# A change to a kernel

A Trainium2 kernel in raw Bass. Each change is traced through the code before it is run; then its result is given, and at the end why.

## The kernel

This version passes the check below. Parts that the changes do not touch are left out, as marked.

~~~python
from contextlib import ExitStack
import concourse.bass as bass
from concourse import mybir
ALU = mybir.AluOpType
ACT = mybir.ActivationFunctionType
AX = mybir.AxisListType
F32 = mybir.dt.float32
BF16 = mybir.dt.bfloat16
I32 = mybir.dt.int32
U8 = mybir.dt.uint8
P = 128
EPS = 1e-5
SLOPE = 0.2
BIG = 1.0e30
SKIP = 1.0e6
G = 7
class Tally:
    def __init__(self, eng, sem):
        self.eng, self.sem, self.n = eng, sem, 0
    def of(self, ins):
        ins.then_inc(self.sem, 1)
        self.n += 1
        return ins
    def wait(self, n=None):
        self.eng.wait_ge(self.sem, self.n if n is None else n)
    def step(self, ins):
        self.of(ins)
        self.wait()
def graph_layers(nc, x, src, dst, ea, typ, w_node, b_node, w_edge, b_edge, w_msg, b_msg, w_rel, att_q,
                 att_k, bias, out):
    N, D = x.shape
    E = src.shape[0]
    R = w_rel.shape[1]
    TL = -(-E // P)
    NG = TL // G
    EP = P * TL
    QF, LAST = E // P, E % P
    GD = G * D
    HALVES = ((0, 512), (512, GD))
    SL = TL
    SC = SL // 2
    assert SL == 2 * SC
    FULL, REST = E // SL, E % SL
    assert D == P and TL % G == 0 and NG % 2 == 0 and QF == TL - 1 and 0 < LAST < P
    assert FULL == P - 1 and 0 < REST < SL
    BR = 10
    BC = N // P // BR
    BREM = N - BC * BR * P
    assert BREM <= P and (N // P) % BR == 0
    SLOTS = 3
    K_A = 3
    K_H = [K_A + NG, K_A + NG + 1 + 13]
    K_M = [K_H[0] + 1, K_H[1] + 2]
    K_E = [K_H[1], BC + 1]
    END = NG * (R - 1)
    TURN = [0] + [5 * g - 1 - max(0, g - NG + 3) for g in range(1, NG)]
    HA = 8
    N0 = (TURN[HA - 1] + 4, TURN[NG - 1] + 4)
    PIECES = 8
    STORE = [n + 2 * (PIECES - 1) for n in N0]
    SUMS = [STORE[0] + 5 + 4 * g for g in range(HA)]
    for g in range(HA, NG):
        SUMS.append(max(SUMS[-1] + 4, STORE[1] + 5, (g + 1) * (R - 1) + (4 if g < NG - 1 else 2)))
    SPARE = HA - 1
    SPREAD = [max(STORE[g >= HA], (g + 1) * (R - 1)) for g in range(NG - 1)]
    SPREAD.append(max(STORE[1], SUMS[SPARE]) + 1)
    REFILLS = [g for g in range(NG) if g != SPARE] + [SPARE]
    SLOTS_ALL = SUMS[-1] + 10
    CARRIES = ("keys", "turn", "turn", "max", None, "sum", "whole", None)
    W = 2 * BR + 2 * G
    XD, XS = 2 * BR, 2 * BR + G
    assert 0 < K_E[1] - K_M[1] < NG and SUMS[HA] > STORE[1] + 2
    x1_table = nc.dram_tensor("x1_table", (EP, D), F32).ap()
    h1_table = nc.dram_tensor("h1_table", (EP, D), F32).ap()
    typ_rows = nc.dram_tensor("typ_rows", (TL, P), U8).ap()
    same_rows = nc.dram_tensor("same_rows", (TL, P), U8).ap()
    alpha_rows = nc.dram_tensor("alpha_rows", (TL, P), F32).ap()
    with ExitStack() as ctx:
        def sb(name, shape, dt=F32):
            return ctx.enter_context(nc.sbuf_tensor(name, shape, dt))
        def sem(name):
            return ctx.enter_context(nc.semaphore(name))
        xs = sb("xs", [P, TL, D])
        ys = sb("ys", [P, TL, D])
        xd = sb("xd", [P, TL, D])
        work = sb("work", [P, 2, GD])
        stage = sb("stage", [P, SLOTS * BR * D])
        opT = sb("opT", [P, 2, GD])
        typB = sb("typB", [P, 2, GD], U8)
        sameB = sb("sameB", [P, 2, GD], U8)
        wr = sb("wr", [P, R, D])
        q8c = sb("q8c", [P, TL, R])
        q8r = sb("q8r", [TL, R, P])
        mixed = sb("mixed", [P, 2, P])
        identS = sb("identS", [P, P + 2])
        carryF = sb("carryF", [TL, TL])
        carryB = sb("carryB", [TL, TL])
        relu_row = sb("relu_row", [P, 2, P])
        turn = sb("turn", [P, P + 1])
        far = sb("far", [1, TL])
        hotE = sb("hot_edges", [P, TL, R], U8)
        wqk = sb("wqk", [P, 2, 2 * R])
        qk = sb("qk", [P, 2, 2])
        bcol = sb("bcol", [P, 8])
        first = sb("first", [P, 2])
        tail = sb("tail", [P, 1])
        skip = sb("skip", [P, 1])
        keep = sb("keep", [TL, 2])
        epsc = sb("epsc", [P, 1])
        srcI = sb("srcI", [P, TL], I32)
# ... lines 111 to 124 left out
        ps_y = ctx.enter_context(nc.psum_tensor("ps_y", [P, 2, 1024], F32))
        ps_t = ctx.enter_context(nc.psum_tensor("ps_t", [P, 1024], F32))
        ps_k = ctx.enter_context(nc.psum_tensor("ps_k", [P, 512], F32))
        ps_s = ctx.enter_context(nc.psum_tensor("ps_s", [P, 512], F32))
# ... lines 129 to 137 left out
        def scr(n, width=1):
            return xd[:, S0 + n:S0 + n + width, :].rearrange("p a b -> p (a b)")
# ... lines 140 to 153 left out
        def slot(c):
            b = c % SLOTS
            return stage[:, b * BR * D:(b + 1) * BR * D].rearrange("p (r d) -> p r d", d=D)
        def grp(t, g):
            return t[:, g * G:g * G + G, :]
        def cols_of(t, g):
            return grp(t, g).rearrange("p a b -> p (a b)")
        def grpc(t, g):
            return t[:, g * G:g * G + G]
        def masked(n):
            return work[:, n % 3, :] if n % 3 < 2 else opT[:, 0, :]
        def alpha_home(g):
            return cols_of(xs, SPARE if g == NG - 1 else g)
        def back(t):
            return ps_s[:, t * P:(t + 1) * P] if t < 4 else ps_k[:, (t - 4) * P:(t - 3) * P]
        def wide(ap, n):
            return ap.unsqueeze(2).to_broadcast([ap.shape[0], ap.shape[1], n])
        def mid(ap, n):
            return ap.unsqueeze(1).to_broadcast([ap.shape[0], n, ap.shape[1]])
# ... lines 173 to 197 left out
        f_rows = [sem(f"f_rows{j}") for j in range(3)]
        f_q = [sem(f"f_q{j}") for j in range(2)]; f_qs = [sem(f"f_qs{j}") for j in range(2)]
# ... lines 200 to 222 left out
        BLOCKS = ((0, Q16), (Q16, QF))
        WHOLE = ((0, 112), (112, FULL))
        N_IDX = 4 + 3 + 3 + 3 + 3 + 2
        N_PAR = 15
        block = ctx.enter_context(nc.Block())
        @block.sync
        def _(sp):
            def load_rows(dest, v, s):
                for lo, hi in BLOCKS:
                    sp.dma_start(dest[lo:hi, :], v[lo * P:hi * P].rearrange("(t p) -> t p", p=P)).then_inc(s, 16)
                sp.dma_start(dest[QF:TL, 0:LAST], v[QF * P:E].unsqueeze(0)).then_inc(s, 16)
            def src_spread(g):
                if (g + 1) * GD <= E:
                    sp.dma_start(srcB, src_pad[:, g * GD:(g + 1) * GD].to_broadcast([P, GD])).then_inc(srcB_in, 16)
                    return
                real = E - g * GD
                sp.dma_start(srcB[:, 0:real], src_pad[:, g * GD:E].to_broadcast([P, real])).then_inc(srcB_in, 16)
                sp.dma_start(srcB[:, real:GD], src_pad[:, 0:GD - real].to_broadcast([P, GD - real])).then_inc(srcB_in, 16)
            def same_spread(n):
                g = n % NG
                sp.dma_start(sameB[:, n % 2, :], same_flat[:, g * GD:(g + 1) * GD].to_broadcast([P, GD])).then_inc(sameB_in[n % 2], 16)
            def typ_spread(n):
                g = n % NG
                sp.dma_start(typB[:, n % 2, :], typ_flat[:, g * GD:(g + 1) * GD].to_broadcast([P, GD])).then_inc(typB_in[n % 2], 16)
            def edges(c):
                t0_, t1_ = 2 * c * G, min(2 * (c + 1) * G, QF)
                sp.dma_start(ys[:, t0_:t1_, :], ea[t0_ * P:t1_ * P].rearrange("(t p) d -> p t d", p=P)).then_inc(ea_in[c], 16)
                if t1_ == QF:
                    sp.dma_start(ys[0:LAST, QF, :], ea[QF * P:E]).then_inc(ea_in[c], 16)
                    sp.dma_start(ys[LAST:P, QF, :], ea[0:P - LAST]).then_inc(ea_in[c], 16)
            def bulk_step(k):
                b = (k - 1) % SLOTS
                sp.wait_ge(b_norm2, k)
                sp.dma_start(o_bulk[:, (k - 1) * BR:k * BR, :], slot(b)).then_inc(bulk_out[b], 16)
                if k + SLOTS - 1 > BC:
                    return
                sp.wait_ge(bulk_out[b], 16 * ((k - 1) // SLOTS + 1))
                if k + SLOTS - 1 == BC:
                    sp.dma_start(slot(b)[0:BREM, 0, :], x[BC * BR * P:N]).then_inc(bulk_in[b], 16)
                    return
                c = k + SLOTS - 1
                sp.dma_start(slot(b), x_bulk[:, c * BR:(c + 1) * BR, :]).then_inc(bulk_in[b], 16)
# ... lines 265 to 300 left out
            for g in range(NG + 1):
# ... lines 302 to 309 left out
                if g:
                    sp.wait_ge(f_rows[0], g)
                    sp.dma_start(grp(x1_rows, g - 1), grp(xd, g - 1)).then_inc(tab_out[0][(g - 1) % 2], 16)
                    bulk_step(K_A + g - 1)
                if g == NG - 1:
                    sp.wait_ge(p_ready, 1)
                    sp.dma_start(wr[:], w_rel[0].rearrange("r f g -> f r g")).then_inc(w0_in, 16)
            def alpha_store(j, half):
                sp.wait_ge(s_alpha[j], half + 1)
                if half:
                    for g in range(HA):
                        sp.wait_ge(al_in[g], 16 * (j + 1))
                    sp.dma_start(alpha_rows, lg).then_inc(al_out, 16)
                else:
                    sp.dma_start(alpha_rows[0:HA * G, :], lg[0:HA * G, :]).then_inc(al_out, 16)
                sp.wait_ge(al_out, 16 * (2 * j + half + 1))
            def alpha_spread(j, g):
                if g < NG - 1:
                    sp.wait_ge(m_used[j], (g + 1) * (R - 1))
                else:
                    sp.wait_ge(g_mul[j], SPARE + 1)
                sp.dma_start(alpha_home(g), alpha_flat[:, g * GD:(g + 1) * GD].to_broadcast([P, GD])).then_inc(al_in[g], 16)
            def sums_step(j, g):
                sp.wait_ge(g_scan[j], g + 1)
                n = (1 + j) * NG + g + 2
                if n < 3 * NG:
                    same_spread(n)
            def h1_store(g):
                sp.wait_ge(f_rows[1], g + 1)
                sp.dma_start(grp(h1_rows, g), grp(ys, g)).then_inc(tab_out[1][g % 2], 16)
            for j in range(2):
                for k in range(K_H[j], K_M[j] - 1):
# ... lines 342 to 367 left out
        def _(pool):
# ... lines 369 to 379 left out
            nc.gpsimd.affine_select(out=skip[:], in_=skip[:], compare_op=ALU.is_ge, fill=-BIG,
                                    base=HA * G - 1, pattern=[[0, 1]], channel_multiplier=-1).then_inc(skips, 1)
            nc.gpsimd.affine_select(out=identS[:], in_=identS[:], compare_op=ALU.not_equal, fill=1.0, base=1,
                                    pattern=[[-1, P + 2]], channel_multiplier=1).then_inc(consts, 1)
            def gather(g, buf, table, idx, sems, bound=None, first=None):
                u = g % 2
                if g >= 2:
                    pool.wait_ge(sems[u], 16 * G * (g // 2))
                for t in range(g * G, g * G + G):
                    if first is not None:
                        behind(g, first + t - g * G)
                    extra = {} if bound is None else dict(bounds_check=bound, oob_is_err=False)
                    nc.gpsimd.indirect_dma_start(
                        out=buf[:, t, :], out_offset=None, in_=table,
                        in_offset=bass.IndirectOffsetOnAxis(ap=idx[:, t:t + 1], axis=0), **extra).then_inc(sems[u], 16)
            def behind(g, n):
# ... lines 396 to 424 left out
                elif n == 2 * G - 1:
                    pool.wait_ge(f_q[0], i)
            pool.wait_ge(src_r, 1)
            for g in range(NG):
# ... lines 429 to 443 left out
            for j in range(2):
# ... lines 445 to 447 left out
                for g in range(NG):
                    pool.wait_ge((a_norm, refill)[j], g + 1 if j == 0 else REFILLS.index(g) + 1)
                    gather(g, xs, (x1_table, h1_table)[j], posI, xs_in[j + 1], EP - 1)
            for b in range(SLOTS):
                pool.wait_ge(bulk_out[b], 16 * len(range(b, BC + 1, SLOTS)))
            for g in range(NG):
                pool.wait_ge(f_rows[2], g + 1)
                for t in range(g * G, g * G + G):
                    if g == NG - 1:
                        pool.wait_ge(f_rows[2], t - g * G + NG)
                    nc.gpsimd.indirect_dma_start(
                        out=out, out_offset=bass.IndirectOffsetOnAxis(ap=outI[:, t:t + 1], axis=0),
# ... lines 460 to 462 left out
        def _(pe):
# ... lines 464 to 467 left out
            pe.wait_ge(dst_f, 1)
            pe.transpose(ps_t[:, 512:512 + TL], dstF, identQ)
            pe.transpose(ps_t[:, 512 + P:512 + P + TL], outF, identQ).then_inc(dst_T, 1)
            pe.wait_ge(diag_r, 1)
            pe.matmul(ps_k[0:TL, P:P + 2 * TL], ones[0:TL, 0:TL], diags, start=True, stop=True).then_inc(diag_p, 1)
            pe.wait_ge(par_in, 16 * N_PAR)
            pe.transpose(ps_t[:, 0:P], w_sm[:, 0, :], ident).then_inc(wmT_p, 1)
            for a in range(2 * R):
                mm = pe.transpose(ps_y[:, a // R, a % R * P:(a % R + 1) * P], w_all[:, a, :], ident)
            mm.then_inc(wrT_p, 1)
            pe.wait_ge(wmT_s, 1)
            pe.matmul(ps_t[:, P:2 * P], w_sm[:, 1, :], w_mT, start=True, stop=True)
            pe.matmul(ps_t[:, 2 * P:3 * P], w_sm[:, 2, :], w_mT, start=True, stop=True)
            pe.wait_ge(bsum_r, 1)
            pe.matmul(ps_t[:, 3 * P:3 * P + 1], w_mT, bcol[:, 2:3], start=True, stop=True).then_inc(mix_p, 1)
            uses = [0]
            def carry_product(mat, rhs, n):
                uses[0] += 1
                pe.wait_ge(cy_in, uses[0])
                pe.matmul(ps_s[0:TL, 0:n], mat[:], rhs, start=True, stop=True).then_inc(cy_ps, 1)
            def carry_turn():
                uses[0] += 1
                pe.wait_ge(cy_in, uses[0])
                pe.transpose(ps_s[:, 0:P], turn[:, 0:P], ident).then_inc(cy_ps, 1)
# ... lines 492 to 496 left out
            def turn_group(buf, g):
                pe.wait_ge(a_Ts, turned[0])
                for t in range(g * G, g * G + G):
                    mm = pe.transpose(ps_t[:, (t - g * G) * P:(t - g * G + 1) * P], buf[:, t, :], ident)
                mm.then_inc(a_T, 1)
                turned[0] += 1
            def query_scores(j, g, ready, n):
                pe.wait_ge(ready, n)
                if g:
                    pe.wait_ge(f_qs[j], g)
                for t in range(G):
                    mm = pe.matmul(ps_k[:, 3 * P + t * R:3 * P + (t + 1) * R], ys[:, g * G + t, :], wqk[:, 0, j * R:(j + 1) * R],
                                   start=True, stop=True)
                mm.then_inc(f_q[j], 1)
            def positions(g):
                pe.wait_ge(p_step, g + 1)
                for t in range(G):
                    o = ps_y[:, 1, t * P:t * P + SC + 1]
                    for u in range(2):
                        for w in range(2):
                            mm = pe.matmul(o, stepT[:, u, t * P:(t + 1) * P], colbf[:, w, u, :],
                                           start=(u == w == 0), stop=(u == w == 1))
                mm.then_inc(p_row, 1)
            def turn_xs(g):
                pe.wait_ge(xs_in[0][g % 2], (g // 2 + 1) * (16 * G))
                turn_group(xs, g)
            def messages(g):
                if g % 2 == 0:
                    pe.wait_ge(ea_in[g // 2], 16 if g < NG - 2 else 48)
                turn_group(ys, g)
                pe.wait_ge(a_Ts, turned[0])
                if g:
                    pe.wait_ge(a_ys, g)
                for lo, hi in HALVES:
                    pe.matmul(ps_y[:, 0, lo:hi], m_node, opT[:, 0, lo:hi], start=True, stop=False)
                    mm = pe.matmul(ps_y[:, 0, lo:hi], m_edge, opT[:, 1, lo:hi], start=False, stop=True)
                mm.then_inc(a_msg, 1)
            for a in range(2 * R):
                mm = pe.matmul(ps_k[:, 2 * a:2 * a + 2], wT[:, a, :], qk[:, a // R, :], start=True, stop=True)
            mm.then_inc(wqk_p, 1)
            def rows_scores(g):
                pe.wait_ge(f_rows[0], g + 1)
                turn_group(xd, g)
                pe.wait_ge(x_used, min(g + 2, NG))
                query_scores(0, g, a_Ts, turned[0])
            pe.wait_ge(wrT_s, 1)
            pe.wait_ge(c_r, 1)
            turn_xs(0)
            messages(0)
            positions(0)
            pe.wait_ge(prol_d, 1)
            pe.wait_ge(wqk_s, 1)
            for g in range(NG):
                if g < NG - 1:
                    turn_xs(g + 1)
                if g:
                    pe.wait_ge(x_used, g)
                if g >= 2:
                    pe.wait_ge(f_qs[0], g - 1)
                pe.wait_ge(a_scan, g + 1)
                for t in range(G):
                    mm = pe.transpose(back(t), ys[:, g * G + t, :], ident)
                mm.then_inc(x_T, 1)
                if g < NG - 1:
                    messages(g + 1)
                if g:
                    rows_scores(g - 1)
                if g < NG - 1:
                    positions(g + 1)
            uses[0] += 1
            pe.wait_ge(cy_in, uses[0])
            pe.transpose(ps_s[:, 0:TL], rcp[:], identQ).then_inc(cy_ps, 1)
            rows_scores(NG - 1)
            held = [()]
            def ps_t_free(*until):
                for s_, n in held[0]:
                    pe.wait_ge(s_, n)
                held[0] = until
            def layer(j):
                def turn_rows(g):
                    pe.wait_ge(xs_in[j + 1][g % 2], (g // 2 + 1) * (16 * G))
                    ps_t_free((m_Ts[j], g + 1))
                    for t in range(G):
                        mm = pe.transpose(ps_t[:, t * P:(t + 1) * P], xs[:, g * G + t, :], ident)
                    mm.then_inc(m_T[j], 1)
                def back_rows(g):
                    pe.wait_ge(g_act[j], g + 1)
                    if j == 0:
                        ps_t_free((f_rows[1], g + 1), (f_qs[1], g + 1))
                    else:
                        ps_t_free((last_used, g + 1))
                    for t in range(G):
                        mm = pe.transpose(ps_t[:, t * P:(t + 1) * P], ys[:, g * G + t, :], ident)
                    if j == 0:
                        for t in range(G):
                            mm = pe.matmul(ps_t[:, GD + t * R:GD + (t + 1) * R], ys[:, g * G + t, :], wqk[:, 0, R:2 * R],
                                           start=True, stop=True)
                    mm.then_inc(g_T[j], 1)
                def carry(p):
                    kind = CARRIES[p]
                    if kind == "keys":
                        uses[0] += 1
                        pe.wait_ge(cy_in, uses[0])
                        pe.transpose(ps_s[0:TL, 0:P], kcol, ident).then_inc(cy_ps, 1)
                    elif kind == "turn":
                        carry_turn()
                    elif kind == "max":
                        carry_product(carryB, mx[:, 0:1], 1)
                    elif kind == "sum":
                        carry_product(carryF, fm[:, P - 1:P], 1)
                    elif kind == "whole":
                        carry_product(carryB, rcp[:, 0:1], 1)
                def key_scores(g):
                    pe.wait_ge(m_Ts[j], g + 1)
                    if g:
                        pe.wait_ge(k_c[j], g)
                    for t in range(G):
                        mm = pe.matmul(ps_k[:, t * R:(t + 1) * R], xs[:, g * G + t, :], wqk[:, 1, j * R:(j + 1) * R],
                                       start=True, stop=True)
                    mm.then_inc(k_s[j], 1)
                def product(g, r, n):
                    u = g % 2
                    if r:
                        pe.wait_ge(m_mask[j], n + 1)
                    for lo, hi in HALVES:
                        rows = masked(n)[:, lo:hi] if r else cols_of(xs, g)[:, lo:hi]
                        mm = pe.matmul(ps_y[:, u, lo:hi], wr[:, r, :], rows, start=(r == 0), stop=(r == R - 1))
                    if r:
                        mm.then_inc(m_used[j], 1)
                pe.wait_ge(f_qs[j], NG)
                for r in range(R):
                    mm = pe.transpose(ps_y[0:TL, 1, r * P:(r + 1) * P], q8c[:, :, r], ident)
                mm.then_inc(q_T, 1)
                turn_rows(0)
                pe.wait_ge(w_diff, j + 1)
                for n in range(SLOTS_ALL):
                    g, r = n // (R - 1), n % (R - 1) + 1
                    if n < END:
                        if r == 1:
                            if g == 1:
                                pe.wait_ge(q_used, j + 1)
                                carry_product(carryB, q8r[:, :, 0], R)
                            pe.wait_ge(m_Ts[j], g + 1)
                            if g >= 2:
# ... lines 641 to 643 left out
                    for s in range(NG):
                        if TURN[s] + 2 == n:
                            key_scores(s)
                        if s and TURN[s] == n:
                            turn_rows(s)
                        if SUMS[s] + 2 == n:
                            back_rows(s)
                    for half in range(2):
                        if n in range(N0[half], STORE[half], 2):
                            carry((n - N0[half]) // 2)
                    if n == STORE[1] + 1:
                        uses[0] += 1
                        pe.wait_ge(cy_in, uses[0])
                        pe.matmul(ps_s[:, 0:1], ident[0:TL, HA * G - 1:HA * G].to_broadcast([TL, P]), keep[:, 1:2],
                                  start=True, stop=True).then_inc(cy_ps, 1)
            for j in range(2):
                layer(j)
        @block.scalar
        def _(act):
            a = nc.scalar
            def copy(o, i_):
                return a.activation(o, i_, ACT.Copy)
            def out_of_psum(o, i_, producer, n, done):
                act.wait_ge(producer, n)
                copy(o, i_).then_inc(done, 1)
            act.dma_start(w_sm[:, 0, :], w_msg).then_inc(par_in, 16)
            act.dma_start(w_sm[:, 1, :], w_node).then_inc(par_in, 16)
# ... lines 671 to 680 left out
            act.wait_ge(wmT_p, 1)
            copy(w_mT, ps_t[:, 0:P]).then_inc(wmT_s, 1)
            act.wait_ge(wrT_p, 1)
            copy(wT[:, 0:R, :], ps_y[:, 0, :].rearrange("p (a b) -> p a b", b=P))
            copy(wT[:, R:2 * R, :], ps_y[:, 1, :].rearrange("p (a b) -> p a b", b=P)).then_inc(wrT_s, 1)
            act.wait_ge(mix_p, 1)
            copy(m_node, ps_t[:, P:2 * P]).then_inc(mix_s, 1)
            copy(m_edge, ps_t[:, 2 * P:3 * P]).then_inc(mix_s, 1)
            def root(k, lo, hi):
                h = k % 2
                return a.activation(sd[:, h, lo:hi], df[:, h, lo:hi], ACT.Sqrt, bias=epsc[:, 0:1], scale=1.0 / D)
            def bulk_norm(k, half, rows=range(BR)):
                h, c, done = k % 2, k - half, (b_norm1, b_norm2)[half]
                for r in rows:
                    n = half * BR + r
                    ins = a.activation(slot(c)[:, r, :], slot(c)[:, r, :], ACT.Identity,
                                       bias=nm[:, h, n:n + 1], scale=rs[:, h, n:n + 1])
                if rows[-1] == BR - 1:
                    ins.then_inc(done, 1)
            def bulk_step(k, first=True, second=True):
                act.wait_ge(b_sum, k + 1)
                root(k, 0 if first else BR, 2 * BR if second else BR).then_inc(b_sd, 1)
                act.wait_ge(b_rs, k + 1)
                if first:
                    bulk_norm(k, 0)
                if second:
                    bulk_norm(k, 1)
            def norm_rows(buf, g, h, o, done, each=False):
                for t in range(G):
                    ins = a.activation(buf[:, g * G + t, :], buf[:, g * G + t, :], ACT.Identity,
                                       bias=nm[:, h, o + t:o + t + 1], scale=rs[:, h, o + t:o + t + 1])
                    if each or t == G - 1:
                        ins.then_inc(done, 1)
            def query_scores_out(j, g):
                out_of_psum(grp(q8c, g), ps_k[:, 3 * P:3 * P + G * R].rearrange("p (t r) -> p t r", r=R), f_q[j], g + 1, f_qs[j])
            turned = [0]
            def turned_out(o):
                turned[0] += 1
                out_of_psum(o, ps_t[:, 0:GD], a_T, turned[0], a_Ts)
            def messages_out(g):
                act.wait_ge(a_msg, g + 1)
                a.activation(cols_of(ys, g), ps_y[:, 0, 0:GD], ACT.Identity, bias=bcol[:, 4:5]).then_inc(a_ys, 1)
            act.wait_ge(wqk_p, 1)
            copy(wqk[:], ps_k[:, 0:4 * R].rearrange("p (a c) -> p c a", c=2)).then_inc(wqk_s, 1)
            act.wait_ge(c_r, 1)
            turned_out(opT[:, 0, :])
# ... lines 727 to 734 left out
            for g in range(NG + 1):
# ... lines 736 to 738 left out
                    act.wait_ge(b_rs, k + 1)
                if g == NG:
                    norm_rows(xd, g - 1, h, XD, f_rows[0])
                if g:
                    bulk_norm(k, 0, range(BR // 2))
                if g > 1:
                    query_scores_out(0, g - 2)
                if g < NG - 1:
                    act.wait_ge(a_msg, g + 1)
                    turned_out(opT[:, 0, :])
                if g:
                    bulk_norm(k, 0, range(BR // 2, BR))
                if g < NG - 1:
                    turned_out(opT[:, 1, :])
                if 0 < g < NG:
                    norm_rows(xd, g - 1, h, XD, f_rows[0])
                if g:
                    bulk_norm(k, 1, range(BR // 2))
                if g < NG - 1:
                    messages_out(g + 1)
                if g:
                    turned_out(cols_of(ys, g - 1))
                    bulk_norm(k, 1, range(BR // 2, BR))
                    norm_rows(xs, g - 1, h, XS, a_norm)
                if g < NG:
                    act.wait_ge(b_sum, k + 2)
                    root(k + 1, 0, W).then_inc(b_sd, 1)
            query_scores_out(0, NG - 1)
            for j in range(2):
                def rows_T(g):
                    out_of_psum(cols_of(xs, g), ps_t[:, 0:GD], m_T[j], g + 1, m_Ts[j])
                def keys_out(g):
                    out_of_psum(grp(k8c, g), ps_k[:, 0:G * R].rearrange("p (t r) -> p t r", r=R), k_s[j], g + 1, k_c[j])
                def products_out(g):
                    out_of_psum(cols_of(ys, g), ps_y[:, g % 2, 0:GD], m_used[j], (g + 1) * (R - 1), m_ys[j])
                for k in range(K_H[j], K_M[j] - 1):
                    bulk_step(k)
                def relu_sums(g):
                    act.wait_ge(g_scan[j], g + 1)
                    a.activation(cols_of(ys, g), cols_of(ys, g), ACT.Relu, bias=bcol[:, 5 + j:6 + j]).then_inc(g_act[j], 1)
                def fill(g):
                    copy(grp(xs, g), mid(relu_row[:, 0, :], G)).then_inc(refill, 1)
                def h1_out(g):
                    act.wait_ge(g_T[0], g + 1)
                    copy(cols_of(ys, g), ps_t[:, 0:GD]).then_inc(f_rows[1], 1)
                    copy(grp(q8c, g), ps_t[:, GD:GD + G * R].rearrange("p (t r) -> p t r", r=R)).then_inc(f_qs[1], 1)
                def last_norm(g):
                    act.wait_ge(f_sum, g + 1)
                    root(g, XD, XD + G).then_inc(f_sd, 1)
                    act.wait_ge(f_rs, g + 1)
                    norm_rows(xd, g, g % 2, XD, f_rows[2], each=g == NG - 1)
                k = K_M[j] - 1
                act.wait_ge(b_sum, k + 1)
                root(k, 0, 2 * BR).then_inc(b_sd, 1)
                rows_T(0)
                act.wait_ge(b_rs, k + 1)
                bulk_norm(k, 0, range(BR // 2))
                for n in range(SLOTS_ALL):
                    g, r = n // (R - 1), n % (R - 1) + 1
                    k = K_M[j] + g
                    if n == 0:
                        bulk_norm(k - 1, 0, range(BR // 2, BR))
                    if k <= K_E[j] and r in (2, 3):
                        bulk_norm(k - 1, 1, range((r - 2) * BR // 2, (r - 1) * BR // 2))
                    if k < K_E[j] and r == 4:
                        act.wait_ge(b_sum, k + 1)
                        root(k, 0, 2 * BR).then_inc(b_sd, 1)
                    if k < K_E[j] and r in (6, 7):
                        if r == 6:
                            act.wait_ge(b_rs, k + 1)
                        bulk_norm(k, 0, range((r - 6) * BR // 2, (r - 5) * BR // 2))
                    for s in range(NG):
                        if TURN[s] + 2 == n:
                            keys_out(s)
                        if s and TURN[s] == n:
                            rows_T(s)
                        if SUMS[s] == n:
                            relu_sums(s)
                        if j == 0 and SUMS[s] + 3 == n:
                            h1_out(s)
                            if s not in (SPARE, NG - 1):
                                fill(s)
                        if j == 1 and SUMS[s] + 6 == n:
                            last_norm(s)
                    for half in range(2):
                        if n == N0[half] + 8:
                            act.wait_ge(s_arg[j], half + 1)
                            ins = a.activation(lg, lg, ACT.Exp)
                            if half:
                                ins = a.activation(keep[:, 0:1], keep[:, 0:1], ACT.Exp)
                            ins.then_inc(s_exp[j], 1)
                    if j == 1 and r == R - 1 and k == K_E[j]:
                        bulk_step(BC + 1, first=False)
                    if n < END and r == R - 1:
                        products_out(g)
                if j == 0:
                    fill(NG - 1)
                    act.wait_ge(g_mul[0], NG)
                    fill(SPARE)
        @block.vector
        def _(dve):
            v = nc.vector
            T = Tally(dve, pro)
            STT, TT, TS = v.scalar_tensor_tensor, v.tensor_tensor, v.tensor_scalar
            scan = v.tensor_tensor_scan
            dve.wait_ge(src_in, 64)
            T.step(v.tensor_copy(srcF, srcR))
            dve.sem_inc(src_f, 1)
            dve.wait_ge(idx_in, 16 * N_IDX)
            T.of(v.tensor_copy(dstF, dstR))
            T.of(TT(same[:], dstR, prevR, ALU.is_equal))
            T.of(TT(nxt[:], dstR, nextR, ALU.is_equal))
            T.of(v.tensor_copy(first[:], dstS[:, 0:SL:SC]))
            T.of(TT(diffS[:, 0:SC], dstS[:, 0:SC], aboveS[:, SC:SL], ALU.subtract))
            T.of(TT(diffS[:, SC:SL], dstS[:, SC:SL], dstS[:, 0:SC], ALU.subtract))
            T.step(v.tensor_copy(typ8, typR))
            T.of(v.tensor_copy(same8, same[:]))
            T.step(STT(outF, nxt[:], SKIP, dstF, ALU.mult, ALU.add))
            dve.sem_inc(flags_f, 1)
            dve.sem_inc(dst_f, 1)
            dve.wait_ge(src_T, 1)
            T.of(v.tensor_copy(srcI[:], ps_s[:, 0:TL]))
            T.step(TS(src1[:], ps_s[:, 0:TL], 1.0, None, ALU.add))
            dve.sem_inc(src_r, 1)
            T.of(scan(pre[:], same[:], same[:], 1.0, ALU.mult, ALU.min))
            T.of(scan(suf[:, ::-1], nxt[:, ::-1], nxt[:, ::-1], 1.0, ALU.mult, ALU.min))
            dve.wait_ge(dst_T, 1)
            T.of(TS(dstG[:], ps_t[:, 512:512 + TL], float(N - 1), None, ALU.min))
            T.step(v.tensor_copy(outI[:], ps_t[:, 512 + P:512 + P + TL]))
            dve.sem_inc(dst_r, 1)
            T.of(TS(lowS, diffS, 255, None, ALU.bitwise_and))
# ... lines 870 to 878 left out
            def spread_steps(g):
                dve.wait_ge(srcB_in, 16 * (g + 1 if g < NG - 1 else g + 2))
                T.of(TS(stepT[:, 0, :], srcB, first[:, 0:1], None, ALU.is_ge))
                T.wait()
                TS(stepT[:, 1, :], srcB, first[:, 1:2], None, ALU.is_ge).then_inc(p_step, 1)
# ... lines 884 to 888 left out
            T.of(v.memset(spread[:, 2 * TL + 1:2 * TL + 2], 0.0))
            T.of(v.tensor_copy(spread[:, 1:2 * TL + 1], ps_k[0:TL, P:P + 2 * TL]))
            T.step(TS(far[0:1, :], ps_k[0:1, P:P + TL], 1.0, BIG, ALU.subtract, ALU.mult))
            T.of(scan(carryF[:], spread[:, 0:TL], identS[0:TL, 0:TL], 0.0, ALU.mult, ALU.add))
            T.step(scan(carryB[:, ::-1], spread[:, TL + 2:2 * TL + 2][:, ::-1], identS[0:TL, 2:TL + 2][:, ::-1],
                        0.0, ALU.mult, ALU.add))
            uses = [0]
            def hand_over():
                uses[0] += 1
                dve.sem_inc(cy_in, 1)
            def take():
                dve.wait_ge(cy_ps, uses[0])
            def carried():
                hand_over()
                take()
            dve.wait_ge(par_in, 16 * N_PAR)
            T.of(TT(bcol[:, 2:3], bcol[:, 0:1], bcol[:, 1:2], ALU.add))
            T.step(TS(relu_row[:], relu_row[:], 0.0, None, ALU.max))
            dve.sem_inc(bsum_r, 1)
            carried()
# ... lines 909 to 911 left out
            dve.wait_ge(mix_s, 2)
            T.step(TT(bcol[:, 4:5], ps_t[:, 3 * P:3 * P + 1], bcol[:, 3:4], ALU.add))
            dve.sem_inc(c_r, 1)
            dve.wait_ge(deg_T, 1)
# ... lines 916 to 918 left out
            def sums(k, lo, hi):
                stats, s2, d = (a[:, k % 2, lo:hi] for a in (st, sm, df))
                T.wait()
                T.of(TT(s2, stats[:, :, 1:3], stats[:, :, 4:6], ALU.add))
                T.step(TT(d, stats[:, :, 1], stats[:, :, 4], ALU.subtract))
                T.step(STT(d, d, 32.0, d, ALU.mult, ALU.mult))
                return TT(d, d, s2[:, :, 1], ALU.add)
            def scales(k, lo, hi):
                dev, s2, r_, n_ = (a[:, k % 2, lo:hi] for a in (sd, sm, rs, nm))
                T.step(v.reciprocal(r_, dev))
                return STT(n_, s2[:, :, 0], -0.5, r_, ALU.mult, ALU.mult)
            def bulk_first(k, rows=range(BR)):
                dve.wait_ge(bulk_in[k % SLOTS], 16 * (k // SLOTS + 1))
                for r in rows:
                    T.of(v.bn_stats(st[:, k % 2, r, :], slot(k)[:, r, :]))
            def bulk_shift(k):
                dve.wait_ge(b_norm1, k)
                T.of(TT(slot(k - 1), slot(k - 1), mid(relu_row[:, 1, :], BR), ALU.add))
            def bulk_second(k, rows=range(BR)):
                for r in rows:
                    if r == 0:
                        T.wait()
                    T.of(v.bn_stats(st[:, k % 2, BR + r, :], slot(k - 1)[:, r, :]))
            def bulk_sums(k, lo=0, hi=2 * BR):
                sums(k, lo, hi).then_inc(b_sum, 1)
            def bulk_scales(k, lo=0, hi=2 * BR):
                dve.wait_ge(b_sd, k + 1)
                scales(k, lo, hi).then_inc(b_rs, 1)
            def bulk_step(k, first=True, second=True):
                if first:
                    bulk_first(k)
                if second:
                    bulk_shift(k)
                    bulk_second(k)
                bulk_sums(k, 0 if first else BR, 2 * BR if second else BR)
                bulk_scales(k, 0 if first else BR, 2 * BR if second else BR)
            def bulk_piece(n, k):
                if 0 < n < 3:
                    bulk_first(k, range((n - 1) * BR // 2, n * BR // 2))
                elif n == 3:
                    bulk_shift(k)
                elif n == 4:
                    bulk_second(k)
                    bulk_sums(k)
                elif n == 6:
                    bulk_scales(k)
            def row_stats(buf, g, h, o):
                for t in range(G):
                    T.of(v.bn_stats(st[:, h, o + t, :], buf[:, g * G + t, :]))
# ... lines 968 to 981 left out
            def running_sums(g, n, done):
                dve.wait_ge(sameB_in[n % 2], 16 * (n // 2 + 1))
                ins = scan(cols_of(ys, g), sameB[:, n % 2, :], cols_of(ys, g), tail[:, 0:1] if g else 0.0, ALU.mult, ALU.add)
                if g < NG - 1:
                    T.step(ins)
                    ins = v.tensor_copy(tail[:], ys[:, g * G + G - 1, P - 1:P])
                ins.then_inc(done, 1)
# ... lines 989 to 1024 left out
            for j in range(2):
# ... lines 1026 to 1039 left out
                def own_queries():
                    take()
                    for r in range(R):
                        T.of(STT(q8r[:, r, :], suf[:], ps_s[0:TL, r:r + 1], q8r[:, r, :], ALU.mult, ALU.add))
                    T.wait()
                    T.step(TT(q8r[:], q8r[:], hot[:], ALU.mult))
                    T.step(v.tensor_reduce(qR[:], q8r[:].rearrange("p r e -> p e r"), AX.X, ALU.add))
                def chain(p, half):
                    if p == 0:
                        lo, hi = (HA, NG) if half else (0, HA)
                        own = slice(lo * G, hi * G)
                        if not half:
                            T.of(v.memset(kcol[:, HA * G:TL], 0.0))
                        dve.wait_ge(k_c[j], hi)
                        T.step(TT(k8c[:, own, :], k8c[:, own, :], hotE[:, own, :], ALU.mult))
                        T.step(v.tensor_reduce(kcol[:, own], k8c[:, own, :], AX.X, ALU.add))
                        hand_over()
                    elif p == 1:
                        take()
                        if half:
                            dve.wait_ge(al_out, 16 * (2 * j + 1))
                        T.step(TT(keyed[:], qR[:], ps_s[0:TL, 0:P], ALU.add))
                        T.step(STT(lg, keyed[:], SLOPE, keyed[:], ALU.mult, ALU.max))
                        if not half:
                            dve.wait_ge(skips, 1)
                            T.step(TS(lg, lg, skip[0:TL, 0:1], None, ALU.add))
                        T.step(scan(fm, gate[:], lg, -BIG, ALU.add, ALU.max))
                        T.step(v.tensor_copy(turn[0:TL, 0:1], fm[:, P - 1:P]))
                        hand_over()
                    elif p == 2:
                        take()
                        T.of(scan(turn[0:1, 1:TL + 1], far[0:1, :], ps_s[0:1, 0:TL], -BIG, ALU.add, ALU.max))
                        T.step(v.memset(turn[0:1, 0:1], -BIG))
                        hand_over()
                    elif p == 3:
                        take()
                        T.step(v.tensor_copy(mx[:, 0:1], ps_s[0:TL, 0:1]))
                        T.step(scan(fm, gate[:], lg, mx[:, 0:1], ALU.add, ALU.max))
                        T.step(TT(t0[:], nxt[:], fm, ALU.mult))
                        T.step(TT(t0[:], fm, t0[:], ALU.subtract))
                        T.step(scan(mx[:, ::-1], nxt[:, ::-1], t0[:, ::-1], 0.0, ALU.mult, ALU.add))
                        hand_over()
                    elif p == 4:
                        take()
                        T.step(STT(mx, suf[:], ps_s[0:TL, 0:1], mx, ALU.mult, ALU.add))
                        if half:
                            T.of(TT(keep[:, 0:1], keep[:, 0:1], mx[:, P - 1:P], ALU.subtract))
                        else:
                            T.of(v.tensor_copy(keep[:, 0:1], mx[:, P - 1:P]))
                        T.step(TT(lg, lg, mx, ALU.subtract))
                        dve.sem_inc(s_arg[j], 1)
                    elif p == 5:
                        dve.wait_ge(s_exp[j], half + 1)
                        T.step(scan(fm, same[:], lg, 0.0, ALU.mult, ALU.add))
                        hand_over()
                    elif p == 6:
                        take()
                        T.step(STT(fm, pre[:], ps_s[0:TL, 0:1], fm, ALU.mult, ALU.add))
# ... lines 1098 to 1100 left out
                        hand_over()
                    elif p == 7:
                        take()
                        T.step(STT(rcp[:], suf[:], ps_s[0:TL, 0:1], rcp[:], ALU.mult, ALU.add))
# ... lines 1105 to 1110 left out
                def own_part():
                    T.step(TT(keep[:, 1:2], keep[:, 1:2], rcp[:, P - 1:P], ALU.mult))
                    T.step(TT(keep[:, 1:2], keep[:, 1:2], keep[:, 0:1], ALU.mult))
                    hand_over()
                def weighted(g):
                    if g == HA:
                        take()
                        T.step(TT(tail[:], tail[:], ps_s[:, 0:1], ALU.mult))
                    dve.wait_ge(m_ys[j], g + 1)
                    dve.wait_ge(al_in[g], 16 * (j + 1))
                    TT(cols_of(ys, g), alpha_home(g), cols_of(ys, g), ALU.mult).then_inc(g_mul[j], 1)
                    dve.wait_ge(g_mul[j], g + 1)
                    running_sums(g, (1 + j) * NG + g, g_scan[j])
                def last_rows(g):
                    dve.wait_ge(g_T[1], g + 1)
                    T.step(TT(cols_of(xd, g), ps_t[:, 0:GD], cols_of(xd, g), ALU.add))
                    dve.sem_inc(last_used, 1)
                    row_stats(xd, g, g % 2, XD)
                    sums(g, XD, XD + G).then_inc(f_sum, 1)
                def last_scales(g):
                    dve.wait_ge(f_sd, g + 1)
                    scales(g, XD, XD + G).then_inc(f_rs, 1)
                for n in range(SLOTS_ALL):
                    g, r = n // (R - 1), n % (R - 1) + 1
                    if n < END:
                        k = K_M[j] + g
                        m = j * NG + g
                        piece = bulk_piece if k < K_E[j] else lambda n, k: None
                        if r == 1:
                            dve.wait_ge(m_Ts[j], g + 1)
                            dve.wait_ge(typB_in[m % 2], 16 * (m // 2 + 1))
                            piece(0, k)
                        if n >= 3:
                            dve.wait_ge(m_used[j], n - 2)
                        STT(masked(n), typB[:, m % 2, :], float(r), cols_of(xs, g),
                            ALU.is_equal, ALU.mult).then_inc(m_mask[j], 1)
                        piece(r, k)
                    for half in range(2):
                        if n in range(N0[half], STORE[half] + 1, 2):
                            chain((n - N0[half]) // 2, half)
                    if n == STORE[1] + 1:
                        own_part()
                    for s in range(NG):
                        if SUMS[s] == n:
                            weighted(s)
                        if j == 1 and SUMS[s] + 6 == n:
                            last_rows(s)
                        if j == 1 and SUMS[s] + 7 == n:
                            last_scales(s)
                    if n == 3 * (R - 1) - 1:
                        own_queries()
                    if j == 1 and n < END and r == R - 1 and K_M[j] + g == K_E[j]:
                        bulk_step(BC + 1, first=False)
_INS = ['x', 'src', 'dst', 'edge_attr_128', 'edge_type_8', 'L0_gnn_W_node', 'L0_gnn_b_node', 'L0_gnn_W_edge',
        'L0_gnn_b_edge', 'L0_gnn_W_msg', 'L0_gnn_b_msg', 'L1_gnn_W', 'L1_gnn_att_q', 'L1_gnn_att_k', 'L1_gnn_bias']
def kernel(**inputs):
    import numpy as np
    import concourse.bacc as bacc
    from concourse.bass_utils import run_bass_kernel_spmd
    nc = bacc.Bacc("TRN2", target_bir_lowering=False, num_devices=1)
    arrays, args = {}, []
    for name in _INS:
        a = np.ascontiguousarray(inputs[name])
        arrays[f"in_{name}"] = a
        args.append(nc.dram_tensor(f"in_{name}", a.shape, mybir.dt.from_np(a.dtype), kind="ExternalInput").ap())
    args.append(nc.dram_tensor("out_0", inputs["x"].shape, F32, kind="ExternalOutput").ap())
    graph_layers(nc, *args)
    r = run_bass_kernel_spmd(nc, [arrays], core_ids=[0])
    return r.results[0]["out_0"]
~~~

## The check

Each version is built for the chip and then run in the instruction-level simulator with its race detector on. The run must end, and the outputs must be finite and agree with the reference within bounds. A version can fail by a data race, a semaphore race, a deadlock, NaN or inf, wrong values, a read of memory that it has not written, or a refusal by the build. The simulator fills memory that was never written with NaN and refuses most reads of bytes that still belong to an earlier tile.

## Change 1, to the kernel above

~~~diff
--- before.py
+++ after.py
@@ -53,15 +53,16 @@
     K_M = [K_H[0] + 1, K_H[1] + 2]
     K_E = [K_H[1], BC + 1]
     END = NG * (R - 1)
-    TURN = [0] + [5 * g - 1 - max(0, g - NG + 3) for g in range(1, NG)]
+    TURN = [0] + [5 * g - 1 - (0, 1, 3)[max(0, g - NG + 3)] for g in range(1, NG)]
     HA = 8
     N0 = (TURN[HA - 1] + 4, TURN[NG - 1] + 4)
     PIECES = 8
     STORE = [n + 2 * (PIECES - 1) for n in N0]
-    SUMS = [STORE[0] + 5 + 4 * g for g in range(HA)]
+    SUMS = [STORE[0] + 5 + 3 * g for g in range(HA)]
     for g in range(HA, NG):
-        SUMS.append(max(SUMS[-1] + 4, STORE[1] + 5, (g + 1) * (R - 1) + (4 if g < NG - 1 else 2)))
+        SUMS.append(max(SUMS[-1] + 3, STORE[1] + 5, (g + 1) * (R - 1) + (5 if g < NG - 1 else 2)))
     SPARE = HA - 1
+    QK = [SUMS[g] > TURN[-1] + 2 for g in range(NG)].index(True)
     SPREAD = [max(STORE[g >= HA], (g + 1) * (R - 1)) for g in range(NG - 1)]
     SPREAD.append(max(STORE[1], SUMS[SPARE]) + 1)
     REFILLS = [g for g in range(NG) if g != SPARE] + [SPARE]
@@ -581,17 +582,26 @@
                     mm.then_inc(m_T[j], 1)
                 def back_rows(g):
                     pe.wait_ge(g_act[j], g + 1)
-                    if j == 0:
+                    if j == 0 and g < QK:
                         ps_t_free((f_rows[1], g + 1), (f_qs[1], g + 1))
+                    elif j == 0:
+                        ps_t_free((f_rows[1], g + 1))
                     else:
                         ps_t_free((last_used, g + 1))
                     for t in range(G):
                         mm = pe.transpose(ps_t[:, t * P:(t + 1) * P], ys[:, g * G + t, :], ident)
-                    if j == 0:
+                    if j == 0 and g < QK:
                         for t in range(G):
                             mm = pe.matmul(ps_t[:, GD + t * R:GD + (t + 1) * R], ys[:, g * G + t, :], wqk[:, 0, R:2 * R],
                                            start=True, stop=True)
                     mm.then_inc(g_T[j], 1)
+                    if j == 0 and g >= QK:
+                        pe.wait_ge(k_c[0], NG)
+                        pe.wait_ge(f_qs[1], g)
+                        for t in range(G):
+                            mm = pe.matmul(ps_k[:, t * R:(t + 1) * R], ys[:, g * G + t, :], wqk[:, 0, R:2 * R],
+                                           start=True, stop=True)
+                        mm.then_inc(f_q[1], 1)
                 def carry(p):
                     kind = CARRIES[p]
                     if kind == "keys":
@@ -781,7 +791,10 @@
                 def h1_out(g):
                     act.wait_ge(g_T[0], g + 1)
                     copy(cols_of(ys, g), ps_t[:, 0:GD]).then_inc(f_rows[1], 1)
-                    copy(grp(q8c, g), ps_t[:, GD:GD + G * R].rearrange("p (t r) -> p t r", r=R)).then_inc(f_qs[1], 1)
+                    if g < QK:
+                        copy(grp(q8c, g), ps_t[:, GD:GD + G * R].rearrange("p (t r) -> p t r", r=R)).then_inc(f_qs[1], 1)
+                def queries_out(g):
+                    out_of_psum(grp(q8c, g), ps_k[:, 0:G * R].rearrange("p (t r) -> p t r", r=R), f_q[1], g - QK + 1, f_qs[1])
                 def last_norm(g):
                     act.wait_ge(f_sum, g + 1)
                     root(g, XD, XD + G).then_inc(f_sd, 1)
@@ -814,11 +827,13 @@
                             rows_T(s)
                         if SUMS[s] == n:
                             relu_sums(s)
+                        if j == 0 and SUMS[s] + 4 == n and s >= QK:
+                            queries_out(s)
                         if j == 0 and SUMS[s] + 3 == n:
                             h1_out(s)
                             if s not in (SPARE, NG - 1):
                                 fill(s)
-                        if j == 1 and SUMS[s] + 6 == n:
+                        if j == 1 and SUMS[s] + 5 == n:
                             last_norm(s)
                     for half in range(2):
                         if n == N0[half] + 8:
@@ -1153,9 +1168,9 @@
                     for s in range(NG):
                         if SUMS[s] == n:
                             weighted(s)
+                        if j == 1 and SUMS[s] + 5 == n:
+                            last_rows(s)
                         if j == 1 and SUMS[s] + 6 == n:
-                            last_rows(s)
-                        if j == 1 and SUMS[s] + 7 == n:
                             last_scales(s)
                     if n == 3 * (R - 1) - 1:
                         own_queries()
~~~

### Trace

1. Hunks in order.
   - Schedule constants: `TURN[NG-1]` is one slot earlier, the `SUMS` spacing is 3 in place of 4, the floor term is +5 in place of +4, and `QK` is new.
   - PE `back_rows`, layer 0, g >= QK: the `ps_t_free` list is shorter. The query matmuls move from `ps_t[:, GD:...]` to `ps_k[:, 0:G*R]`. They are issued after `g_T[0]` is incremented, and `f_q[1]` is incremented after them.
   - ACT: `h1_out` drops the query copy for g >= QK, and `queries_out` is new (reads `ps_k`, writes `q8c`, increments `f_qs[1]`).
   - ACT loop: `queries_out` at SUMS+4, and `last_norm` at SUMS+5.
   - DVE: `last_rows` at SUMS+5, and `last_scales` at SUMS+6.

2. Numbers. `ps_y[:, a // R, ...]` with 1024 columns per half and P = 128 suggests R = 8, so R-1 = 7 and GD = 896. NG is not printed. The bulk arithmetic needs 13 steps inside layer 0, and TL = 7*NG <= 128, so the even candidates are 14, 16 and 18. With NG = 16 the old code would have TURN[12] = 59 = SUMS[0]+2. PE would then call `back_rows(0)` and `turn_rows(12)` in one slot, the latter waiting for the ACT `h1_out(0)` of slot 60 while ACT stands at slot 59 in `rows_T(12)`. NG = 18 gives the same clash. A kernel that passes must therefore have NG = 14, where TURN[12] = 58.

3. New schedule at NG = 14. TURN ends 54, 58, 61. N0 = (38, 65) and STORE = (52, 79). SUMS = 57, 60, 63, 66, 69, 72, 75, 78, 84, 87, 90, 93, 96, 100. SLOTS_ALL = 110 and END = 98. TURN[-1]+2 = 63, and the first SUMS above it is 66, so QK = 3. The assertion SUMS[8] = 84 > 81 holds.

4. Can the earlier turns close a cycle through `ps_t`? PE calls `back_rows` at 59, 62, 65, ... and `turn_rows` at 58 and 61. The turn at 61 waits for `f_rows[1]` and `f_qs[1]` >= 1, both incremented by ACT in slot 60. `back_rows(1)` at 62 waits for `m_Ts[0]` >= 14, from ACT slot 61. No slot holds both calls, so no cycle appears.

5. Is `ps_t_free((f_rows[1], g + 1))` a malformed call? The inner pair is a single positional argument, so `until` is a tuple holding one pair and the unpacking loop works. For g >= 3 nothing in `ps_t` beyond column 896 is written, so waiting for `f_rows[1]` alone covers the bank.

6. Is `ps_k[:, 0:56]` free when group 3 writes it? `pe.wait_ge(k_c[0], NG)` needs all 14 `keys_out` copies. The last is in ACT slot 63, before PE slot 68, where `back_rows(3)` runs. `pe.wait_ge(f_qs[1], g)` for g = 3 needs the three copies made by `h1_out(0..2)`. For g = 4 it needs `queries_out(3)`, in ACT slot 70, against PE slot 71. The last group waits for 13. The TensorE write and the ACT read of this bank therefore alternate, as the Trainium skill's PSUM page demands per bank and quadrant.

7. Semaphore values of the new pair: PE increments `f_q[1]` once per group from 3 to 13, eleven in total, and `queries_out(g)` waits for g-2, which is 1 to 11. `f_qs[1]` ends at 3 + 11 = 14. Layer 1 begins with `pe.wait_ge(f_qs[j], NG)`, so `key_scores(0)` of layer 1 cannot overwrite an unread `ps_k`. These counts close.

8. What do the moved matmuls read, and who writes those bytes next? For g = 3, PE now issues:
   - seven transposes from `ys[:, g * G + t, :]` to `ps_t`, then `mm.then_inc(g_T[j], 1)`;
   - the waits for `k_c[0]` and `f_qs[1]`;
   - seven `pe.matmul(ps_k[...], ys[:, g * G + t, :], wqk[:, 0, R:2 * R], ...)`, which read feature-major `ys` columns 21 to 27 as the stationary operand;
   - `f_q[1]`.

   The ACT side in slot 69 is `act.wait_ge(g_T[0], g + 1)`, then `copy(cols_of(ys, g), ps_t[:, 0:GD])`. `cols_of(ys, 3)` is exactly `ys[:, 21:28, :]`, 896 columns on all partitions.

9. Is that copy held until the matmuls have read? Formerly the only `g_T[0]` increment was on the last query matmul, so the wait covered both sets of reads. Now it is on the last transpose. The Trainium skill's TensorE page states that matmuls complete in program order, which makes the increment cover the transposes but none of the matmuls issued later. ACT's only wait on `f_q[1]` is in `queries_out(3)`, slot 70, after `h1_out(3)` in slot 69 in ACT's order. Nor do `k_c[0]` or `f_qs[1]` help, since PE waits for those and they can only delay its reads. Nothing orders the ACT write of `ys` against the PE read.

10. Could another edge save a later group? For g = 8, `h1_out` runs at 87 and `queries_out` at 88; for g = 13, at 103 and 104. The order is the same in each case. The access is unordered in eleven groups, and an overwritten `ys` would feed row-major data to the score product.

11. The layer 1 shifts: DVE `last_rows(g)` in slot SUMS+5 waits for `g_T[1]`, incremented by PE at SUMS+2. ACT `last_norm` at SUMS+5 waits for `f_sum`, from DVE in the same slot. Then DVE `last_scales` at SUMS+6 needs `f_sd`, from ACT at SUMS+5. The DVE mask at SUMS+6 needs a product of slot SUMS+3, which PE reaches without this ACT step. `last_scales(s)` precedes `weighted(s+2)` in the DVE loop. No cycle is visible.

12. Does the tighter SUMS spacing starve `weighted`? `products_out(g)` is in ACT slot 7(g+1)-1. For g = 13 that is 97 against 100, and for g = 8, 62 against 84. The carry from `own_part` at slot 80 is taken at 84. These close by their waits.

13. Weighing: the counts, the `ps_k` bank and the slot order hold together. The fault is in the placement of `g_T[0]`: from group 3 of layer 0, ACT overwrites `ys` with no edge after PE's query reads. It is unordered on every schedule and comes before any wrong output could be compared. The forecast is a data race on `ys` between the ACT copy in `h1_out` and the query matmuls.

Verdict before the run: it fails with a data race (chance of passing: 4 in 100).

### Result

The version failed with a data race.

~~~text
RaceCondition: Single-core race (core 0)
WRITE(ys) without proper synchronization with prior op READ(ys) which is PE instruction #1402, but this WRITE is only synchronized with PE instructions through #1401.
Prior Instruction I-4027 :  PE Matmult wait:S[f_qs1]>=3 out=[dt.float32@ps_k_set:[[512, 128], [1, 8]]] in=[dt.float32@wqk_set+8:[[32, 128], [1, 8]], dt.float32@ys_set+2688:[[12544, 128], [1, 128]]] start_tensor_calc=True stop_tensor_calc=True tile_size=(128, 128) tile_position=(0, 0) 
Current Instruction I-6189 : ACT Activation wait:S[g_T0]>=4 out=[dt.float32@ys_set+2688:[[12544, 128], [1, 896]]] in=[dt.float32@ps_t_set:[[1024, 128], [1, 896]], 0, 1, 0] func=ActivationFunctionType.Copy  update:S[f_rows1]++1
~~~

## Trying a fix

Step 9 found this fault. `I-6189` is the ACT copy in `h1_out(3)`, with `S[g_T0]>=4`; `I-4027` is a group 3 query matmul, with `S[f_qs1]>=3`, and offset 2688 is 21*128. ACT must also wait for this group's `f_q[1]` before overwriting `ys`.

~~~diff
--- before.py
+++ after.py
@@ -791,4 +791,6 @@
                 def h1_out(g):
                     act.wait_ge(g_T[0], g + 1)
+                    if g >= QK:
+                        act.wait_ge(f_q[1], g - QK + 1)
                     copy(cols_of(ys, g), ps_t[:, 0:GD]).then_inc(f_rows[1], 1)
                     if g < QK:
~~~

The count `g - QK + 1` includes the last query matmul of the same group, so the copy follows all reads. PE needs `f_qs[1] >= g`, which ACT supplies at SUMS[g-1]+4, at least two slots before the new wait at SUMS[g]+3, so no cycle arises. Layer 1 never calls `h1_out`. The remaining risk is a hidden fault in the tighter schedule, especially where left-out sync and tensor waits decide; it looks modest. Chance of passing: 85 in 100.

The patched version passed the check.

The run confirms that the added `f_q[1]` wait cures the race in the simulator; the patched version was not run on a chip. It keeps the whole change and adds only needed order: the overlap that it takes away, of the `h1_out` copy with its group's query matmuls, was the race itself. Making the increment that `h1_out` awaits come with the last of those matmuls, as before the change, would also order the copy; that was not run. For group 3, `f_qs[1] >= g` is met by `h1_out(2)` at SUMS[2]+3, not at "SUMS[g-1]+4".

## Why change 1 failed

The deciding rule is partly in the code and partly in the page that step 9 cites: matmuls complete in program order, so an increment covers its own instruction and earlier ones, never later ones. Before the change the query matmuls stood ahead of the `g_T[0]` increment, so ACT's wait covered them.

A chip is exposed too: the skill's architecture page calls unsynchronised access to the same memory a real hazard, and a query matmul that read late would take overwritten `ys` data as its input. Not run on a chip.

The trace in hindsight. The forecast was right. Step 9 decided it, and step 8 had set the two accesses side by side; both hold. The message settles the inferred sizes of step 2: a `ys` row of 12544 elements is 98*128, so NG = 14, and the `[1, 8]` operands give R = 8. It also bears out QK = 3 of step 3. The patched version keeps the `ps_k` bank, the semaphore counts and the new slots of steps 4 to 7, 11 and 12, so the doubts closed there stay closed in the simulator.

To carry over. When PE work is moved behind a semaphore increment that another engine takes as leave to overwrite an operand, check that every PE read of that operand still precedes the increment; a second semaphore on the moved work helps only if it is awaited before the overwrite.
